# A change to a kernel

A Trainium2 kernel in raw Bass. Each change is traced through the code before it is run; then its result is given, and at the end why.

## The inputs

From the reference program:

~~~python
kernel_name = 'mk_conv_attn_hybrid_d2_conv_nchw256_r4_a270c8'
~~~

The reference program's inputs, by name, type and shape:

~~~text
x: float32 [4, 64, 16, 16]
L0_conv_ln2d_w: float32 [64]
L0_conv_ln2d_b: float32 [64]
L0_conv_inproj_w: float32 [64, 64]
L0_conv_inproj_b: float32 [64]
L0_conv_dw2d_w: float32 [64, 3, 3]
L0_conv_dw2d_b: float32 [64]
L0_conv_ssm_ln_w: float32 [64]
L0_conv_ssm_ln_b: float32 [64]
L0_conv_ssm_in_w: float32 [256, 64]
L0_conv_ssm_in_b: float32 [256]
L0_conv_ssm_dw_w: float32 [128, 3]
L0_conv_ssm_dw_b: float32 [128]
L0_conv_ssm_out_w: float32 [64, 128]
L0_conv_ssm_out_b: float32 [64]
L0_conv_outproj_w: float32 [64, 64]
L0_conv_outproj_b: float32 [64]
L1_attn_W_qkv: float32 [192, 64]
L1_attn_b_qkv: float32 [192]
L1_attn_kln_w: float32 [16, 1, 4]
L1_attn_kln_b: float32 [16, 1, 4]
L1_attn_vln_w: float32 [16, 1, 4]
L1_attn_vln_b: float32 [16, 1, 4]
L1_attn_W_proj: float32 [64, 64]
L1_attn_b_proj: float32 [64]
L1_ffn_Wg: float32 [64, 8]
L1_ffn_bg: float32 [8]
L1_ffn_W1: float32 [8, 64, 256]
L1_ffn_b1: float32 [8, 256]
L1_ffn_W2: float32 [8, 256, 64]
L1_ffn_b2: float32 [8, 64]
~~~

## The kernel

This version passes the check below. Parts that the changes do not touch are left out, as marked.

~~~python
from contextlib import ExitStack
import concourse.bass as bass
from concourse import mybir
F32 = mybir.dt.float32
F32R = mybir.dt.float32r
BF16 = mybir.dt.bfloat16
I32 = mybir.dt.int32
ALU = mybir.AluOpType
ACT = mybir.ActivationFunctionType
AX = mybir.AxisListType
LN_EPS_CONV = 1e-6
LN_EPS_TOKEN = 1e-5
STD_EPS_HEAD = 1e-5
TINY_VARIANCE = 1e-19
CLAMP = 1e4
# ... lines 16 to 19 left out
 V_OUT_B, V_Q_B, V_PROJ_B, V_KLN_W, V_KLN_B, V_SSM_DW) = range(16)
# ... lines 21 to 23 left out
def conv_attention_moe(nc: bass.Bass, a: dict, shapes: dict, out: bass.AP):
    B, C, H, W = shapes["x"]
    L = H * W
    P = 128
    PAIRS = B // 2
    T = L // P
    HID = shapes["L0_conv_ssm_in_w"][0] // 2
    HEADS, _, HC = shapes["L1_attn_kln_w"]
    E, _, FH = shapes["L1_ffn_W1"]
# ... lines 33 to 38 left out
    with ExitStack() as ctx:
        def sb(name, shape, dt=F32):
            return ctx.enter_context(nc.sbuf_tensor(name, shape, dt))
# ... lines 42 to 45 left out
        psT = ps("psT", [P, PAIRS, 512])
        psM = ps("psM", [P, PAIRS, 512])
        psA = ps("psA", [P, PAIRS, 512])
        psB = ps("psB", [P, PAIRS, 512])
# ... lines 50 to 62 left out
        proj_w = late[:, 4 * P:5 * P]
        outproj_dup = late[:, 5 * P:5 * P + C]
        kv_bias = late[:, 5 * P + C:7 * P + C]
        vln_w = late[:, 7 * P + C:8 * P + C]
        vln_b = late[:, 8 * P + C:9 * P + C]
        v_end = 9 * P + C
        gate_w = late[:, v_end:v_end + E]
        gate_b = late[:, v_end + E:v_end + 2 * E]
        warm = sb("warm", [P, P], BF16)
# ... lines 72 to 86 stand in the diff
        rev8 = sb("rev8", [P, E])
        center = sb("center", [P, P])
        mean_of = sb("mean_of", [P, P])
# ... lines 90 to 95 left out
        sout_w = sb("sout_w", [P, 3, P])
        sout_b = sb("sout_b", [P, 1])
# ... lines 98 to 105 stand in the diff
        mv = sb("mv", [P, PAIRS, 4, 2])
        cen_sq = sb("cen_sq", [P, PAIRS, L])
# ... lines 108 to 113 left out
        norm_d = sb("norm_d", [P, PAIRS, 2 * T, 2, C])
# ... lines 115 to 126 left out
        xa_c = sb("xa_c", [P, PAIRS, L])
        x1_xa = sb("x1_xa", [P, PAIRS, L])
        kv_sq = sb("kv_sq", [P, PAIRS, T, 2 * P])
        ss = sb("ss", [P, PAIRS, T * 4 * HEADS])
        ss_ln = sb("ss_ln", [P, PAIRS, T * 4 * HEADS])
# ... lines 132 to 146 stand in the diff
        xl = sb("xl", [P, PAIRS, 2 * L], F32R)
        lg = sb("lg", [P, PAIRS, 4, E])
# ... lines 149 to 164 left out
        gates_t = sb("gates_t", [P, PAIRS, T, 2, E])
# ... lines 166 to 170 left out
        part_sum = sb("part_sum", [P, 2, L])
        fin = sb("fin", [P, PAIRS, L])
# ... lines 173 to 184 stand in the diff
        Q = {n: [sem(f"{n}_{h}") for h in range(PAIRS)] for n in pair_names}
        def per_q(ap):
            return ap.rearrange("p (q l) -> p q l", q=2)
        def cols(i, n=1):
            return vec[:, i:i + n]
        def hidden_bank(c):
            return (psA, psB)[c % 2][:, c // 2 % 2, :]
        def copies_bank(h):
            return (psM, psT)[h][:, h, :]
# ... lines 194 to 197 left out
        def _(sp):
# ... lines 199 to 201 left out
            sp.dma_start(late[:, :], a["late"]).then_inc(S["late_in"], 16)
# ... lines 203 to 221 left out
        def _(pool):
            def identity():
                nc.gpsimd.memset(ident[:, :], 0.0).then_inc(S["ident0"], 1)
                pool.wait_ge(S["ident0"], 1)
                nc.gpsimd.affine_select(out=ident[:, :], in_=ident[:, :], compare_op=ALU.not_equal, fill=1.0, base=0,
                                        pattern=[[-1, P]], channel_multiplier=1).then_inc(S["ident_ok"], 1)
# ... lines 228 to 231 left out
            def borders_less_bias():
                pool.wait_ge(S["in_b_ok"], 1)
                pool.wait_ge(S["zeros_ok"], 1)
                for edge in (zpad[:, :, 0:H + 2:H + 1, :], zpad[:, :, 1:H + 1, 0:W + 2:W + 1]):
                    nc.gpsimd.tensor_scalar(edge, edge, in_b[:, 0:1], -1.0, ALU.add, ALU.mult).then_inc(S["border_ok"], 1)
            def ones_everywhere():
                nc.gpsimd.memset(ones[:, :], 1.0).then_inc(S["ones_ok"], 1)
# ... lines 239 to 245 stand in the diff
                               allow_small_or_imprecise_dtypes=True).then_inc(S["rev_ok"], 1)
            def mask_of_heads():
                hm = head_mask[:, :].rearrange("p (g d) -> p g d", d=HC)
                nc.gpsimd.memset(head_mask[:, :], 1.0 / L).then_inc(S["mask0"], 1)
                pool.wait_ge(S["mask0"], 1)
                nc.gpsimd.affine_select(out=hm, in_=hm, compare_op=ALU.is_ge, fill=0.0, base=0,
                                        pattern=[[-HC, P // HC], [0, HC]], channel_multiplier=1)\
                    .then_inc(S["mask1"], 1)
                pool.wait_ge(S["mask1"], 1)
                nc.gpsimd.affine_select(out=hm, in_=hm, compare_op=ALU.is_ge, fill=0.0, base=HC - 1,
                                        pattern=[[HC, P // HC], [0, HC]], channel_multiplier=-1)\
                    .then_inc(S["mask_ok"], 1)
            def ssm_out_weights():
                pool.wait_ge(S["early_in"], 16)
                pool.wait_ge(S["ssm_in"], 16)
                for tap, (fwd, bwd) in enumerate(((0, 2), (1, 1), (2, 0))):
                    for d, k in enumerate((fwd, bwd)):
                        nc.gpsimd.tensor_scalar(sout_w[:, tap, d * C:(d + 1) * C], sout_raw[:, d * C:(d + 1) * C],
                                                cols(V_SSM_DW + k), None, ALU.mult).then_inc(S["sout_w_ok"], 1)
            def wrap_columns(h):
                pool.wait_ge(S["u_ok"], 2 * h + 2)
                pool.wait_ge(S["zeros_ok"], 3)
                nc.gpsimd.tensor_copy(u_sb[:, h, :, 1:W], u_sb[:, h, :, L:L + W - 1]).then_inc(S["u_left"], 1)
                nc.gpsimd.tensor_copy(u_sb[:, h, :, L + W:L + 2 * W - 1],
                                      u_sb[:, h, :, W + 1:2 * W]).then_inc(S["u_right"], 1)
                pool.wait_ge(S["u_right"], h + 1)
# ... lines 272 to 281 left out
            def attention_residual(h):
                pool.wait_ge(S["x1_ok"], h + 1)
                pool.wait_ge(Q["c_norm"][h], 2)
                nc.gpsimd.tensor_tensor(x1_xa[:, h, :], x1[:, h, :], xa_c[:, h, :], ALU.add).then_inc(S["x1xa_ok"], 1)
                pool.wait_ge(S["x1xa_ok"], h + 1)
            def token_rsqrt(h):
                pool.wait_ge(Q["t2_mv"][h], 1)
                pool.wait_ge(S["half_ok"], 1)
                nc.gpsimd.tensor_scalar(var_eps[:, h, :], mv[:, h, :, 1], LN_EPS_TOKEN, None, ALU.add)\
                    .then_inc(S["vare_ok"], 1)
                pool.wait_ge(S["vare_ok"], h + 1)
                nc.gpsimd.tensor_tensor(rstd4[:, h, :], var_eps[:, h, :], minus_half[:, :], ALU.pow)\
                    .then_inc(Q["t2_rstd"][h], 1)
            def accumulate(i):
                h = i // (E // 2)
                pool.wait_ge(S["prod_ok"], 2 * i + 2)
                if i % (E // 2) == 0:
                    pool.wait_ge(S["t2_ok"], h + 1)
                    nc.gpsimd.tensor_tensor(acc[:, h, 0, :], t2[:, h, :], prod[:, 0, :], ALU.add).then_inc(S["acc_ok"], 1)
                    nc.gpsimd.tensor_copy(acc[:, h, 1, :], prod[:, 1, :]).then_inc(S["acc_ok"], 1)
                else:
                    pool.wait_ge(S["acc_ok"], 2 * i)
                    nc.gpsimd.tensor_tensor(acc[:, h, :, :], acc[:, h, :, :], prod[:, 2 * i % 4:2 * i % 4 + 2, :],
                                            ALU.add).then_inc(S["acc_ok"], 2)
# ... lines 306 to 308 left out
            zero_borders()
            borders_less_bias()
# ... lines 311 to 316 stand in the diff
            ones_beside_values()
            bad_dirs(1, 0)
# ... lines 319 to 334 left out
        def _(act):
            act.dma_start(early[:, :], a["early"]).then_inc(S["early_in"], 16)
            nc.scalar.preload_act_table_set("natural_log_exp_and_others")
            def center_squares(n, h):
                act.wait_ge(Q["cen_ps"][h], n + 1)
                nc.scalar.activation(cen_sq[:, h, :], psT[:, h, 0:L], ACT.Square).then_inc(Q["sq_ok"][h], 1)
            def rsqrt(n, h, eps):
                act.wait_ge(Q["var_ps"][h], n + 1)
                nc.scalar.activation(lnv[:, h, :], psT[:, h, L:2 * L], ACT.Ln, bias=eps).then_inc(Q["t_lnv"][h], 1)
# ... lines 344 to 360 left out
            def ssm_weights():
                act.wait_ge(S["ssm_in"], 16)
                act.wait_ge(S["early_in"], 16)
                nc.scalar.activation(ssm_w[:, :, :, :].rearrange("p g q o -> p (g q) o"), ssm_in[:, 0:4, :], ACT.Copy,
                                     scale=cols(V_LN1_W)).then_inc(S["ssm_w_ok"], 1)
            def ssm_biases():
# ... lines 367 to 369 left out
                nc.scalar.activation(ssm_b[:, 1:2], psB[:, 1, 1:2], ACT.Identity, bias=cols(V_SSM_G_B))\
# ... lines 371 to 373 left out
                nc.scalar.activation(sout_b0[:, :], psB[:, 1, 2:3], ACT.Identity, bias=cols(V_SSM_OUT_B))\
# ... lines 375 to 377 left out
                nc.scalar.mul(out_b[:, :], cols(V_OUT_B), 1.0 / CLAMP).then_inc(S["out_b_ok"], 1)
            def ssm_gate(h, q):
                act.wait_ge(S["ag_ps"], 2 * h + q + 1)
                act.wait_ge(S["ssm_nb_ok"], 1)
                nc.scalar.activation(gate_s[:, h, q, :], (psA, psB)[q][:, h, L:2 * L], ACT.Exp, bias=ssm_nb[:, :],
                                     scale=-1.0).then_inc(S["expg_ok"], 1)
                act.wait_ge(S["expg_ok"], 2 * h + q + 1)
                nc.scalar.activation(gate_s[:, h, q, :], gate_s[:, h, q, :], ACT.Ln, bias=1.0).then_inc(S["lng_ok"], 1)
                act.wait_ge(S["lng_ok"], 2 * h + q + 1)
                nc.scalar.activation(gate_s[:, h, q, :], gate_s[:, h, q, :], ACT.Exp, scale=-1.0)\
                    .then_inc(S["sig_ok"], 1)
            def w1_high(i):
                act.wait_ge(S["w1_in"], 16)
                nc.scalar.copy(w1_hl[:, 2 * i:2 * i + 2, :], w1_nat[:, 2 * i:2 * i + 2, :]).then_inc(S["w1h_ok"], 1)
            def gate_high():
                act.wait_ge(S["late_in"], 16)
# ... lines 394 to 400 stand in the diff
                nc.scalar.activation(dirs_sign[:, h, k, :], bank, ACT.Sign, bias=sout_b[:, 0:1],
                                     scale=1.0 / CLAMP).then_inc(S["dsign_ok"], 1)
            def conv_out(h):
                act.wait_ge(S["out_ps"], h + 1)
                act.wait_ge(S["out_b_ok"], 1)
                nc.scalar.activation(o_sb[:, h, :], psM[:, h, 0:L], ACT.Identity, bias=out_b[:, 0:1],
                                     scale=1.0 / CLAMP).then_inc(S["o_ok"], 1)
                nc.scalar.activation(o_sign[:, h, :], psM[:, h, 0:L], ACT.Sign, bias=out_b[:, 0:1],
                                     scale=1.0 / CLAMP).then_inc(S["osign_ok"], 1)
            def squares(h, t):
                act.wait_ge(S["kv_ps"], 2 * h + t + 1)
                nc.scalar.activation(kv_sq[:, h, t, :], (psA, psB)[t][:, h, 0:2 * P], ACT.Square)\
                             .then_inc(S["kvsq_ok"], 1)
            def head_rstd(h):
                act.wait_ge(S["ss_ok"], 2 * h + 2)
                nc.scalar.activation(ss_ln[:, h, :], ss[:, h, :], ACT.Ln, scale=1.0 / (HC - 1),
                                     bias=TINY_VARIANCE).then_inc(S["ssln_ok"], 1)
                act.wait_ge(S["ssln_ok"], h + 1)
                nc.scalar.activation(std[:, h, :], ss_ln[:, h, :], ACT.Exp, scale=0.5).then_inc(S["std_ok"], 1)
                act.wait_ge(S["std_ok"], h + 1)
# ... lines 421 to 426 stand in the diff
            def query_out(h):
                act.wait_ge(S["query_ps"], h + 1)
                nc.scalar.activation(query[:, h, :], psM[:, h, L:2 * L], ACT.Identity, bias=cols(V_Q_B))\
                             .then_inc(S["query_ok"], 1)
            def proj_gelu(h):
                act.wait_ge(S["p_ps"], h + 1)
                nc.scalar.activation(gelu_p[:, h, :], psM[:, h, 0:L], ACT.Gelu, bias=cols(V_PROJ_B))\
                             .then_inc(S["gelu_ok"], 1)
            def token_high(h):
                act.wait_ge(S["xdup_ps"], h + 1)
                nc.scalar.copy(xh[:, h, :], copies_bank(h)).then_inc(S["xh_ok"], 1)
            def hidden_gelu(n):
# ... lines 439 to 441 left out
                nc.scalar.activation(hs[:, n % RING, :], hidden_bank(n), ACT.Gelu,
                                     bias=cols(V_B1 + n % (E * CK))).then_inc(S["h_ok"], 1)
            def gate_tanh(h):
                act.wait_ge(S["ld_ok"], h + 1)
                nc.scalar.activation(th[:, h, :, :], ld[:, h, :, :], ACT.Tanh, scale=0.5).then_inc(S["th_ok"], 1)
# ... lines 447 to 470 left out
            w1_high(0)
            w1_high(1)
# ... lines 473 to 478 stand in the diff
            center_squares(2, 0)
            rsqrt(2, 0, LN_EPS_TOKEN)
# ... lines 481 to 487 left out
            query_out(0)
            w1_high(2)
# ... lines 490 to 495 stand in the diff
            nc.scalar.preload_act_table_set("gelu_and_others")
            query_out(1)
            token_high(0)
            hidden_gelu(0)
# ... lines 500 to 505 stand in the diff
            hidden_gelu(6)
            hidden_gelu(7)
# ... lines 508 to 535 left out
        def _(pe):
# ... lines 537 to 582 left out
            def convolution(h, first, last):
                if first == 0:
                    pe.wait_ge(S["z_ok"], h + 1)
                    pe.wait_ge(S["border_ok"], 2)
                for i in range(first, last):
                    dy, dx = divmod(PE_TAPS[i], 3)
                    pe.wait_ge(S["diag_ok"], i + 1)
                    m = nc.tensor.matmul(psA[:, h, 0:L].rearrange("p (y x) -> p y x", x=W), conv_diag[:, i, :],
                                         zpad[:, h, dy:dy + H, dx:dx + W], start=(i == 0), stop=(i == len(PE_TAPS) - 1))
                if last == len(PE_TAPS):
                    m.then_inc(S["conv_ps"], 1)
            def ssm_products(h):
                pe.wait_ge(Q["c_norm"][h], 1)
# ... lines 596 to 598 left out
                for g in (1, 0):
                    for q, bank in enumerate((psA, psB)):
                        rows = slice(q * C, (q + 1) * C)
                        m = nc.tensor.matmul(bank[:, h, g * L:(g + 1) * L], ssm_w[rows, g, q, :], norm_c[rows, h, :],
                                             start=True, stop=True)
                        if g == 0:
                            m.then_inc(S["ag_ps"], 1)
            def raster(h, q):
                pe.wait_ge(S["sout_w_ok"], 6)
                pe.wait_ge(S["zeros_ok"], 3)
                pe.wait_ge(S["u_ok"], 2 * h + q + 1)
                bank = psA[:, h, q * L:(q + 1) * L]
# ... lines 611 to 618 stand in the diff
                nc.tensor.matmul(bank, sout_w[:, 1, :], u_sb[:, h, :, W:W + L], start=True, stop=False)
                pe.wait_ge(S["u_left"], h + 1)
# ... lines 621 to 632 stand in the diff
                pe.wait_ge(S["dclean_ok"], 2 * h + k + 1)
                for q in range(2):
                    m = nc.tensor.matmul(psM[q * C:(q + 1) * C, h, 0:L], outproj_q[:, :],
# ... lines 636 to 638 left out
            def keys_values(h, t):
                bank = (psA, psB)[t]
                pe.wait_ge(S["kvb_part"], 7)
                pe.wait_ge(S["row_ok"], 1)
# ... lines 643 to 660 stand in the diff
                nc.tensor.transpose(psM[:, 1, L:L + P], q_w, ident[:, :]).then_inc(S["qwT_ps"], 1)
            def query_product(h):
                pe.wait_ge(Q["c_norm"][h], 2)
# ... lines 664 to 677 stand in the diff
                    for q in range(2):
                        src = norm_d[:, h, q * T + t, :, :].rearrange("p a c -> p (a c)")
                        m = nc.tensor.transpose(copies_bank(h)[:, (q * T + t) * P:(q * T + t + 1) * P], src, ident[:, :])
                m.then_inc(S["xdup_ps"], 1)
            def logits(h):
                pe.wait_ge(S["xh_ok"], h + 1)
                pe.wait_ge(S["xl_ok"], h + 1)
                pe.wait_ge(S["gatel_ok"], 1)
                for g in range(4):
                    for x_part in (xh, xl):
                        m = nc.tensor.matmul(psT[:, h, E * g:E * (g + 1)], x_part[:, h, g * P:(g + 1) * P], gate_hl[:, :],
                                             start=(x_part is xh), stop=(x_part is xl))
                m.then_inc(S["lg_ps"], 1)
            def hidden(n):
                h, e = divmod(n, E)
# ... lines 693 to 699 stand in the diff
                    c = CK * n + k
                    if c >= 4:
# ... lines 702 to 705 left out
            def output(n):
                bank, c0 = output_slot(n)
                if n == 0:
                    pe.wait_ge(S["w2_in"], 16)
                if n in (0, 2):
                    pe.wait_ge(S["gelu_ok"], n // 2 + 1)
                if n >= 4 and (n % 2 == 0 or n == 15):
                    pe.wait_ge(S["prod_ok"], 14 if n == 15 else n - 2)
                for k in range(CK):
                    s = CK * n + k
                    pe.wait_ge(S["h_ok"], s + 1)
                    for q in range(2):
                        m = nc.tensor.matmul(psM[q * C:(q + 1) * C, bank, c0:c0 + L], w2_sb[:, s % (E * CK), :],
                                             hs[:, s % RING, q * L:(q + 1) * L], start=(k == 0), stop=(k == CK - 1))
                m.then_inc(S["e_ps"], 1)
            def gate_rows(h):
                pe.wait_ge(S["gates_ok"], h + 1)
# ... lines 723 to 725 left out
                m.then_inc(S["rows_ps"], 1)
# ... lines 727 to 746 left out
            keep_clock(3, psB[:, 0, :])
            ssm_products(0)
            ssm_products(1)
            keep_clock(2, psT[:, 1, :])
            raster(0, 0)
            raster(0, 1)
# ... lines 753 to 758 stand in the diff
            column(1)
            centered(2, 0, x1)
            keep_clock(5, psT[:, 1, :])
            variance(2, 0)
            outproj_y(1)
            outproj(1, 0)
# ... lines 765 to 770 stand in the diff
            centered(2, 1, x1)
            keep_clock(2, psM[:, 1, :])
            variance(2, 1)
            keep_clock(5, psM[:, 1, :])
# ... lines 775 to 782 stand in the diff
            keep_clock(8, psB[:, 0, :])
# ... lines 784 to 790 stand in the diff
            hidden(2)
            logits(0)
# ... lines 793 to 827 left out
        def _(dve):
# ... lines 829 to 866 left out
            def normalised_copies(h):
                dve.wait_ge(Q["t2_rstd"][h], 1)
                for g in range(4):
                    t, q = divmod(g, 2)
                    src = psT[:, h, g * C:(g + 1) * C].unsqueeze(1).to_broadcast([P, 2, C])
# ... lines 872 to 876 left out
            def conv_tap(i, h):
# ... lines 878 to 881 left out
                if i == 0:
                    dve.wait_ge(S["early_in"], 16)
                    dve.wait_ge(S["z_ok"], h + 1)
                    dve.wait_ge(S["border_ok"], 2)
                    dve.wait_ge(S["convb_ok"], 1)
                    nc.vector.tensor_scalar(y, z, w, conv_b[:, :], ALU.mult, ALU.add).then_inc(Q["taps"][h], 1)
                else:
                    dve.wait_ge(Q["taps"][h], i)
                    nc.vector.scalar_tensor_tensor(out=y, in0=z, scalar=w, in1=y, op0=ALU.mult, op1=ALU.add)\
                        .then_inc(Q["taps"][h], 1)
            def conv_sum(h):
                dve.wait_ge(Q["taps"][h], len(dve_taps))
                dve.wait_ge(S["conv_ps"], h + 1)
                nc.vector.tensor_tensor(y_sb[:, h, :], psA[:, h, 0:L], y_sb[:, h, :], ALU.add).then_inc(S["y_ok"], 1)
            by_head = kvT.rearrange("p (h d) -> p h d", d=HC)
            by_head_b = kv_bias.rearrange("p (h d) -> p h d", d=HC)
            def weight_sums():
                dve.wait_ge(S["late_in"], 16)
                nc.vector.tensor_scalar(outproj_q[:, :], outproj_dup, 0.25 * CLAMP, None, ALU.mult)\
                             .then_inc(S["outq_ok"], 1)
                nc.vector.tensor_reduce(kv_gsum[:, :], by_head, AX.X, ALU.add).then_inc(S["kvg_ok"], 1)
                nc.vector.tensor_reduce(kv_bsum[:, :], by_head_b, AX.X, ALU.add).then_inc(S["kvbg_ok"], 1)
            def gated_u(h, q):
                dve.wait_ge(S["ag_ps"], 2 * h + q + 1)
                dve.wait_ge(S["ssm_b_ok"], 2)
                dve.wait_ge(S["sig_ok"], 2 * h + q + 1)
                nc.vector.scalar_tensor_tensor(out=u_sb[:, h, q, W:W + L], in0=(psA, psB)[q][:, h, 0:L],
                                               scalar=ssm_b[:, 0:1], in1=gate_s[:, h, q, :], op0=ALU.add,
# ... lines 910 to 926 stand in the diff
                    nc.vector.tensor_tensor(kv_br[r:r + 32, :], kv_b[r:r + 32, :], kv_b3[r:r + 32, :], ALU.subtract)\
                        .then_inc(S["kvb_part"], 1)
                dve.wait_ge(S["kvb_part"], 3)
                for r in (32, 64):
                    nc.vector.tensor_copy(kv_b3[r:r + 32, :], kv_br[r:r + 32, :]).then_inc(S["kvb_part"], 1)
                dve.wait_ge(S["kvb_part"], 5)
                nc.vector.tensor_tensor(kv_br[64:96, :], kv_br[64:96, :], kv_b3[64:96, :], ALU.subtract)\
# ... lines 934 to 949 stand in the diff
                                        ALU.subtract).then_inc(S["gatel_ok"], 1)
            def w1_low(i):
                dve.wait_ge(S["w1h_ok"], i + 1)
                rows, experts = slice(C, P), slice(2 * i, 2 * i + 2)
                nc.vector.tensor_tensor(w1_hl[rows, experts, :], w1_nat[rows, experts, :],
                                        w1_hl[rows, experts, :].bitcast(F32), ALU.subtract).then_inc(S["w1l_ok"], 1)
            def clean_dirs(h, k):
                dve.wait_ge(S["dirs_ok"], 2 * h + k + 1)
                dve.wait_ge(S["dsign_ok"], 2 * h + k + 1)
# ... lines 959 to 974 left out
            def residual(h):
                dve.wait_ge(S["oclean_ok"], h + 1)
                dve.wait_ge(Q["x_in"][h], 16)
                nc.vector.scalar_tensor_tensor(out=x1[:, h, :], in0=o_sb[:, h, :], scalar=CLAMP, in1=x_sb[:, h, :],
                                               op0=ALU.mult, op1=ALU.add).then_inc(S["x1_ok"], 1)
            def square_sums(h, t):
                dve.wait_ge(S["kvsq_ok"], 2 * h + t + 1)
                per_head = 4 * HEADS
                nc.vector.tensor_reduce(ss[:, h, t * per_head:(t + 1) * per_head],
                                        kv_sq[:, h, t, :].rearrange("p (h d) -> p h d", d=HC), AX.X, ALU.add)\
                    .then_inc(S["ss_ok"], 1)
# ... lines 986 to 1013 stand in the diff
                nc.vector.tensor_tensor(t2[:, h, :], gelu_p[:, h, :], x1_xa[:, h, :], ALU.add).then_inc(S["t2_ok"], 1)
            def token_low(h):
                dve.wait_ge(S["xh_ok"], h + 1)
                nc.vector.tensor_tensor(xl[:, h, :], copies_bank(h), xh[:, h, :].bitcast(F32), ALU.subtract)\
                    .then_inc(S["xl_ok"], 1)
# ... lines 1019 to 1023 left out
            def over_e(ap):
                return ap.unsqueeze(2).to_broadcast([P, 4, E])
            rev = rev8[:, :].unsqueeze(1).to_broadcast([P, 4, E])
            def largest(h):
                dve.wait_ge(S["lg_ps"], h + 1)
                dve.wait_ge(S["rev_ok"], 1)
                chain(h, nc.vector.tensor_tensor(lg[:, h], psT[:, h, 0:4 * E].rearrange("p (g e) -> p g e", e=E),
                                                 gate_b.unsqueeze(1).to_broadcast([P, 4, E]), ALU.add))
                chain(h, nc.vector.tensor_reduce(m1[:, h], lg[:, h], AX.X, ALU.max))
                chain(h, nc.vector.tensor_tensor(eq1[:, h], lg[:, h], over_e(m1[:, h]), ALU.is_equal))
                chain(h, nc.vector.tensor_tensor(pr1[:, h], eq1[:, h], rev, ALU.mult))
# ... lines 1035 to 1040 left out
                nc.vector.tensor_tensor(m12[:, h], m1[:, h], m2[:, h], ALU.add).then_inc(S["m12_ok"], 1)
# ... lines 1042 to 1059 left out
            def gated(n):
                h, e = divmod(n, E)
                bank, c0 = output_slot(n)
# ... lines 1063 to 1084 left out
            def last_sum():
                dve.wait_ge(S["psum_ok"], 2)
                dve.wait_ge(S["prod_ok"], 16)
                nc.vector.tensor_tensor(fin[:, 1, :], part_sum[:, 1, :], prod[:, 3, :], ALU.add).then_inc(S["fin_ok"], 1)
# ... lines 1089 to 1106 left out
            normalise(1, 1, norm_c)
            kv_weights()
            gated_u(0, 0)
# ... lines 1110 to 1118 stand in the diff
            clean_out(0)
            residual(0)
            clean_dirs(1, 1)
            w1_low(0)
            normalise(2, 0, xa_c)
# ... lines 1124 to 1126 left out
            square_sums(0, 1)
            kv_scaled(0, 0)
            kv_scaled(0, 1)
# ... lines 1130 to 1136 stand in the diff
            stats(0)
            kv_scaled(1, 0)
            kv_scaled(1, 1)
# ... lines 1140 to 1146 stand in the diff
            largest(0)
            second(0)
# ... lines 1149 to 1176 left out
def lay_out(inputs):
# ... lines 1178 to 1185 left out
    heads, _, hc = v["L1_attn_kln_w"].shape
# ... lines 1187 to 1238 left out
~~~

## The check

Each version is built for the chip and then run in the instruction-level simulator with its race detector on. The run must end, and the outputs must be finite and agree with the reference within bounds. A version can fail by a data race, a semaphore race, a deadlock, NaN or inf, wrong values, a read of memory that it has not written, or a refusal by the build. The simulator fills memory that was never written with NaN and refuses most reads of bytes that still belong to an earlier tile.

## Change 1, to the kernel above

~~~diff
--- before.py
+++ after.py
@@ -72,15 +72,12 @@
         ident = sb("ident", [P, P])
         ones = sb("ones", [P, P])
         share = sb("share", [3 * 32, P], BF16)
-        kv_b3 = sb("kv_b3", [3 * 32, 2 * P], BF16)
-        kv_br = sb("kv_br", [3 * 32, 2 * P])
+        kv_b3 = sb("kv_b3", [3 * 32, 3 * P], BF16)
+        kv_br = sb("kv_br", [3 * 32, 3 * P])
         head_mask = sb("head_mask", [P, P])
         conv_diag = sb("conv_diag", [P, len(PE_TAPS), P])
-        ln_kv = sb("ln_kv", [P, P])
-        ln_v = sb("ln_v", [P, P])
-        ln_vb = sb("ln_vb", [P, P])
-        ln_kbv = sb("ln_kbv", [P, P])
-        kln_bL = sb("kln_bL", [P, 1])
+        kln_diag = sb("kln_diag", [P, 2, P])
+        kln_rows = sb("kln_rows", [P, 2, P])
         out_b = sb("out_b", [P, 1])
         sout_b0 = sb("sout_b0", [P, 1])
         minus_half = sb("minus_half", [P, 4])
@@ -98,8 +95,8 @@
         outproj_q = sb("outproj_q", [P, C])
         kv_gsum = sb("kv_gsum", [P, 4 * HEADS])
         kv_bsum = sb("kv_bsum", [P, 4 * HEADS])
-        kv_w = sb("kv_w", [P, 2 * P])
-        kv_b = sb("kv_b", [P, 2 * P])
+        kv_w = sb("kv_w", [P, 3 * P])
+        kv_b = sb("kv_b", [P, 3 * P])
         w1_hl = sb("w1_hl", [P, E, FH], F32R)
         gate_hl = sb("gate_hl", [P, E], F32R)
         st = sb("st", [P, PAIRS, 4, 6])
@@ -132,15 +129,12 @@
         std = sb("std", [P, PAIRS, T * 4 * HEADS])
         std_ln = sb("std_ln", [P, PAIRS, T * 4 * HEADS])
         rinv = sb("rinv", [P, PAIRS, T * 4 * HEADS])
-        kv_n = sb("kv_n", [P, PAIRS, T, 2 * P + 1])
-        k_sum = sb("k_sum", [P, PAIRS, 1])
+        kv_n = sb("kv_n", [P, PAIRS, T, 2, P + 1])
         heads1 = sb("heads1", [P, PAIRS, P])
-        heads2 = sb("heads2", [P, PAIRS, P])
-        heads3 = sb("heads3", [P, PAIRS, P])
         heads = sb("heads", [P, PAIRS, P])
         q_wT = sb("q_wT", [P, P])
         query = sb("query", [P, PAIRS, L])
-        ret = sb("ret", [P, PAIRS, L])
+        heads_proj = sb("heads_proj", [P, PAIRS, P])
         gelu_p = sb("gelu_p", [P, PAIRS, L])
         t2 = sb("t2", [P, PAIRS, L])
         xh = sb("xh", [P, PAIRS, 2 * L], F32R)
@@ -173,12 +167,12 @@
         names = """early_in ssm_in late_in w1_in w2_in
             warm_ok mean_ok center_ok zw_ps z_w_ok ident0 ident_ok zeros_ok border_ok tapsum_ok convb_ok mask0 mask1 mask_ok ones_ok row_ok rev_ok kvb_part half_ok
             in_w_ok inb_ps in_b_ok diag_ok ssm_w_ok ssmb_ps ssm_b_ok ssm_nb_ok sout_w_ok sout_b0_ok sout_b_ok
-            out_b_ok outq_ok kvg_ok kvw_ok qwT_ps qwT_ok kvbg_ok kvb_ok lnv_ok lnkv_ok w1h_ok w1l_ok gateh_ok gatel_ok
+            out_b_ok outq_ok kvg_ok kvw_ok qwT_ps qwT_ok kvbg_ok kvb_ok vvw_ok wv_ps klnd_ok kln_ps kln_ok w1h_ok w1l_ok gateh_ok gatel_ok
             h_ps h_ok e_ps prod_ok acc_ok psum_ok fin_ok out_done""".split()
-        once_per_pair = """vare_ok z_ps z_ok conv_ps y_ok ag_ps expg_ok lng_ok sig_ok u_ok u_left u_right dirs_ps dirs_ok dsign_ok
+        once_per_pair = """vare_ok z_ps z_ok conv_ps y_ok ag_ps expg_ok lng_ok sig_ok u_ok u_left u_right rast_ps col_ps dirs_ok dsign_ok
             dbad_ok dlim_ok dclean_ok out_ps o_ok osign_ok obad_ok olim_ok oclean_ok x1_ok x1xa_ok kv_ps
-            kvsq_ok ss_ok ssln_ok std_ok stdln_ok rinv_ok kvn_ok heads_ps ksum_ok h1_ok h2_ok h3_ok heads_ok
-            query_ps query_ok ret_ps ret_ok p_ps gelu_ok t2_ok xdup_ps xh_ok xl_ok lg_ps m12_ok ld_ok th_ok gates_ok rows_ps
+            kvsq_ok ss_ok ssln_ok std_ok stdln_ok rinv_ok kvn_ok heads_ps h1_ok heads_ok hp_ps hp_ok
+            query_ps query_ok p_ps gelu_ok t2_ok xdup_ps xh_ok xl_ok lg_ps m12_ok ld_ok th_ok gates_ok rows_ps
             rows_ok""".split()
         pair_names = "x_in cen_ps sq_ok var_ps t_lnv t_rstd c_norm t2T_ps t2_stats t2_mv t2_rstd t2_norm taps gate_chain rows_out wbc_in0 wbc_in1 wbc_in2 wbc_in3".split()
         S = {n: sem(n) for n in names + once_per_pair}
@@ -239,7 +233,12 @@
             def share_of_rows():
                 nc.gpsimd.memset(share[:, :], 1.0 / 32).then_inc(S["row_ok"], 1)
             def ones_beside_values():
-                nc.gpsimd.memset(kv_n[:, :, :, 2 * P:2 * P + 1], 1.0).then_inc(S["ones_ok"], 1)
+                nc.gpsimd.memset(kv_n[:, :, :, 0, P:P + 1], 1.0).then_inc(S["ones_ok"], 1)
+            def value_weights():
+                pool.wait_ge(S["kvw_ok"], 1)
+                nc.gpsimd.tensor_tensor(kv_w[:, 2 * P:3 * P], kv_w[:, P:2 * P], vln_w, ALU.mult).then_inc(S["vvw_ok"], 1)
+                pool.wait_ge(S["kvb_ok"], 1)
+                nc.gpsimd.tensor_tensor(kv_b[:, 2 * P:3 * P], kv_b[:, P:2 * P], vln_w, ALU.mult).then_inc(S["vvw_ok"], 1)
             def small_constants():
                 nc.gpsimd.memset(minus_half[:, :], -0.5).then_inc(S["half_ok"], 1)
                 nc.gpsimd.iota(rev8[:, :], pattern=[[-1, E]], base=E, channel_multiplier=0,
@@ -311,6 +310,7 @@
             mask_of_heads()
             ssm_out_weights()
             wrap_columns(0)
+            value_weights()
             bad_dirs(0, 0)
             bad_dirs(0, 1)
             wrap_columns(1)
@@ -394,7 +394,10 @@
                 nc.scalar.copy(gate_hl[:, :], gate_w).then_inc(S["gateh_ok"], 1)
             def ssm_out(h, k):
                 bank = (psA, psB)[k][:, h, :]
-                act.wait_ge(S["dirs_ps"], 2 * h + k + 1)
+                if k == 0:
+                    act.wait_ge(S["rast_ps"], 2 * h + 2)
+                else:
+                    act.wait_ge(S["col_ps"], h + 1)
                 act.wait_ge(S["sout_b_ok"], 1)
                 nc.scalar.activation(dirs[:, h, k, :], bank, ACT.Identity, bias=sout_b[:, 0:1],
                                      scale=1.0 / CLAMP).then_inc(S["dirs_ok"], 1)
@@ -421,6 +424,14 @@
                 nc.scalar.activation(std_ln[:, h, :], std[:, h, :], ACT.Ln, bias=STD_EPS_HEAD).then_inc(S["stdln_ok"], 1)
                 act.wait_ge(S["stdln_ok"], h + 1)
                 nc.scalar.activation(rinv[:, h, :], std_ln[:, h, :], ACT.Exp, scale=-1.0).then_inc(S["rinv_ok"], 1)
+            def key_norm_diagonals():
+                act.wait_ge(S["early_in"], 16)
+                act.wait_ge(S["ident_ok"], 1)
+                nc.scalar.activation(kln_diag[:, 0, :], ident[:, :], ACT.Copy, scale=cols(V_KLN_W)).then_inc(S["klnd_ok"], 1)
+                nc.scalar.activation(kln_diag[:, 1, :], ident[:, :], ACT.Copy, scale=cols(V_KLN_B)).then_inc(S["klnd_ok"], 1)
+            def heads_with_projection(h):
+                act.wait_ge(S["hp_ps"], h + 1)
+                nc.scalar.copy(heads_proj[:, h, :], psT[:, h, L:L + P]).then_inc(S["hp_ok"], 1)
             def query_weights():
                 act.wait_ge(S["qwT_ps"], 1)
                 nc.scalar.copy(q_wT[:, :], psM[:, 1, L:L + P]).then_inc(S["qwT_ok"], 1)
@@ -473,6 +484,7 @@
             ssm_out(0, 0)
             ssm_out(0, 1)
             ssm_out(1, 0)
+            key_norm_diagonals()
             query_weights()
             conv_out(0)
             ssm_out(1, 1)
@@ -490,6 +502,7 @@
             w1_high(3)
             squares(1, 0)
             squares(1, 1)
+            heads_with_projection(0)
             proj_gelu(0)
             nc.scalar.preload_act_table_set("natural_log_exp_and_others")
             head_rstd(1)
@@ -500,6 +513,7 @@
             hidden_gelu(1)
             hidden_gelu(2)
             hidden_gelu(3)
+            heads_with_projection(1)
             proj_gelu(1)
             hidden_gelu(4)
             hidden_gelu(5)
@@ -611,8 +625,7 @@
                 nc.tensor.matmul(bank, sout_w[:, 1, :], u_sb[:, h, q, W:W + L], start=True, stop=False)
                 nc.tensor.matmul(bank[:, 1:L], sout_w[:, 0, :], u_sb[:, h, q, W:W + L - 1], start=False, stop=False)
                 m = nc.tensor.matmul(bank[:, 0:L - 1], sout_w[:, 2, :], u_sb[:, h, q, W + 1:W + L], start=False, stop=True)
-                if q == 1:
-                    m.then_inc(S["dirs_ps"], 1)
+                m.then_inc(S["rast_ps"], 1)
             def column(h):
                 pe.wait_ge(S["u_ok"], 2 * h + 2)
                 bank = per_q(psB[:, h, :])
@@ -621,12 +634,13 @@
                 nc.tensor.matmul(bank, sout_w[:, 0, :], u_sb[:, h, :, 0:L], start=False, stop=False)
                 pe.wait_ge(S["u_right"], h + 1)
                 nc.tensor.matmul(bank, sout_w[:, 2, :], u_sb[:, h, :, 2 * W:2 * W + L], start=False,
-                                 stop=True).then_inc(S["dirs_ps"], 1)
+                                 stop=True).then_inc(S["col_ps"], 1)
             def outproj_y(h):
                 pe.wait_ge(S["late_in"], 16)
                 pe.wait_ge(S["y_ok"], h + 1)
                 if h == 1:
                     pe.wait_ge(S["qwT_ok"], 1)
+                    pe.wait_ge(S["kln_ok"], 1)
                 nc.tensor.matmul(psM[:, h, 0:L], outproj_w, y_sb[:, h, :], start=True, stop=False)
             def outproj(h, k):
                 pe.wait_ge(S["outq_ok"], 1)
@@ -643,18 +657,35 @@
                 pe.wait_ge(Q["c_norm"][h], 2)
                 pe.wait_ge(S["kvw_ok"], 1)
                 pe.wait_ge(S["dsign_ok"], 2 * h + t + 1)
-                nc.tensor.matmul(bank[:, h, 0:2 * P], share[:, :], kv_b3[:, :], start=True, stop=False)
-                nc.tensor.matmul(bank[:, h, 0:2 * P], xa_c[:, h, t * P:(t + 1) * P], kv_w[:, :],
+                nc.tensor.matmul(bank[:, h, 0:2 * P], share[:, :], kv_b3[:, 0:2 * P], start=True, stop=False)
+                nc.tensor.matmul(bank[:, h, 0:2 * P], xa_c[:, h, t * P:(t + 1) * P], kv_w[:, 0:2 * P],
                                  start=False, stop=True).then_inc(S["kv_ps"], 1)
+            def weighted_values(h):
+                pe.wait_ge(S["kvb_part"], 7)
+                pe.wait_ge(S["row_ok"], 1)
+                pe.wait_ge(Q["c_norm"][h], 2)
+                pe.wait_ge(S["vvw_ok"], 2)
+                for t in range(T):
+                    dst = psT[:, h, t * P:(t + 1) * P]
+                    nc.tensor.matmul(dst, share[:, :], kv_b3[:, 2 * P:3 * P], start=True, stop=False)
+                    m = nc.tensor.matmul(dst, xa_c[:, h, t * P:(t + 1) * P], kv_w[:, 2 * P:3 * P], start=False, stop=True)
+                m.then_inc(S["wv_ps"], 1)
             def head_products(h):
                 pe.wait_ge(S["ones_ok"], 2)
+                pe.wait_ge(S["late_in"], 16)
                 for t in range(T):
-                    pe.wait_ge(S["kvn_ok"], 2 * h + t + 1)
-                    nc.tensor.matmul(psA[:, h, L:L + P + 1], kv_n[:, h, t, 0:P], kv_n[:, h, t, P:2 * P + 1],
-                                     start=(t == 0), stop=(t == T - 1))
-                    m = nc.tensor.matmul(psT[:, h, 0:P], ones[:, :], kv_n[:, h, t, P:2 * P],
-                                         start=(t == 0), stop=(t == T - 1))
+                    pe.wait_ge(S["kvn_ok"], 4 * h + 2 * t + 2)
+                    nc.tensor.matmul(psA[:, h, L:L + P + 1], kv_n[:, h, t, 1, 0:P], kv_n[:, h, t, 0, :],
+                                     start=(t == 0), stop=False)
+                    m = nc.tensor.matmul(psA[:, h, L:L + P + 1], vln_b, kv_n[:, h, t, 0, :],
+                                         start=False, stop=(t == T - 1))
                 m.then_inc(S["heads_ps"], 1)
+            def key_norm_rows():
+                pe.wait_ge(S["klnd_ok"], 2)
+                pe.wait_ge(S["mask_ok"], 1)
+                pe.wait_ge(S["qwT_ok"], 1)
+                nc.tensor.matmul(psM[:, 1, L:2 * L], head_mask[:, :], kln_diag[:, :, :].rearrange("p a d -> p (a d)"),
+                                 start=True, stop=True).then_inc(S["kln_ps"], 1)
             def query_transpose():
                 pe.wait_ge(S["late_in"], 16)
                 pe.wait_ge(S["ident_ok"], 1)
@@ -664,14 +695,18 @@
                 pe.wait_ge(S["qwT_ok"], 1)
                 nc.tensor.matmul(psM[:, h, L:2 * L], q_wT[:, :], xa_c[:, h, :], start=True, stop=True)\
                              .then_inc(S["query_ps"], 1)
-            def retrieval(h):
+            def projection_of_input(h):
+                pe.wait_ge(Q["c_norm"][h], 2)
+                pe.wait_ge(S["query_ok"], h + 1)
+                nc.tensor.matmul(psM[:, h, 0:L], proj_w, xa_c[:, h, :], start=True, stop=False)
+            def projected_heads(h):
                 pe.wait_ge(S["heads_ok"], h + 1)
+                nc.tensor.matmul(psT[:, h, L:L + P], heads[:, h, :], proj_w, start=True, stop=True).then_inc(S["hp_ps"], 1)
+            def projection(h):
+                pe.wait_ge(S["hp_ok"], h + 1)
                 pe.wait_ge(S["query_ok"], h + 1)
-                nc.tensor.matmul(psA[:, h, 0:L], heads[:, h, :], query[:, h, :], start=True, stop=True)\
-                             .then_inc(S["ret_ps"], 1)
-            def projection(h):
-                pe.wait_ge(S["ret_ok"], h + 1)
-                nc.tensor.matmul(psM[:, h, 0:L], proj_w, ret[:, h, :], start=True, stop=True).then_inc(S["p_ps"], 1)
+                nc.tensor.matmul(psM[:, h, 0:L], heads_proj[:, h, :], query[:, h, :], start=False, stop=True)\
+                             .then_inc(S["p_ps"], 1)
             def token_copies(h):
                 for t in range(T):
                     pe.wait_ge(Q["t2_norm"][h], t + 1 if h == 0 else T)
@@ -693,7 +728,7 @@
                 if h == 0 and e % 2 == 0:
                     pe.wait_ge(S["w1l_ok"], e // 2 + 1)
                 if n <= 1:
-                    pe.wait_ge(S["ret_ok"], n + 1)
+                    pe.wait_ge(S["heads_ok"], n + 1)
                     pe.wait_ge(S["dsign_ok"], 2 * n + 2)
                 pe.wait_ge(S["xl_ok"], h + 1)
                 for k in range(CK):
@@ -753,6 +788,7 @@
             column(0)
             raster(1, 0)
             raster(1, 1)
+            key_norm_rows()
             outproj_y(0)
             outproj(0, 0)
             outproj(0, 1)
@@ -765,6 +801,7 @@
             outproj(1, 1)
             keep_clock(1, psT[:, 1, :])
             query_product(0)
+            weighted_values(0)
             keys_values(0, 0)
             keys_values(0, 1)
             keep_clock(2, psT[:, 1, :])
@@ -775,8 +812,10 @@
             head_products(0)
             keys_values(1, 0)
             keys_values(1, 1)
-            retrieval(0)
+            projection_of_input(0)
+            projected_heads(0)
             query_product(1)
+            weighted_values(1)
             projection(0)
             keep_clock(4, psB[:, 0, :])
             t2_to_tokens(0)
@@ -784,7 +823,8 @@
             head_products(1)
             token_copies(0)
             keep_clock(4, psB[:, 0, :])
-            retrieval(1)
+            projection_of_input(1)
+            projected_heads(1)
             hidden(0)
             hidden(1)
             projection(1)
@@ -910,17 +950,18 @@
                                                op1=ALU.mult).then_inc(S["u_ok"], 1)
             def kv_weights():
                 dve.wait_ge(S["kvg_ok"], 1)
-                nc.vector.scalar_tensor_tensor(out=kv_w[:, :].rearrange("p (h d) -> p h d", d=HC),
+                nc.vector.scalar_tensor_tensor(out=kv_w[:, 0:2 * P].rearrange("p (h d) -> p h d", d=HC),
                                                in0=kv_gsum[:, :].unsqueeze(2).to_broadcast([P, 4 * HEADS, HC]),
                                                scalar=-1.0 / HC, in1=by_head, op0=ALU.mult, op1=ALU.add)\
                                                             .then_inc(S["kvw_ok"], 1)
                 dve.wait_ge(S["kvbg_ok"], 1)
-                nc.vector.scalar_tensor_tensor(out=kv_b[:, :].rearrange("p (h d) -> p h d", d=HC),
+                nc.vector.scalar_tensor_tensor(out=kv_b[:, 0:2 * P].rearrange("p (h d) -> p h d", d=HC),
                                                in0=kv_bsum[:, :].unsqueeze(2).to_broadcast([P, 4 * HEADS, HC]),
                                                scalar=-1.0 / HC, in1=by_head_b, op0=ALU.mult, op1=ALU.add)\
                                                             .then_inc(S["kvb_ok"], 1)
             def kv_bias_parts():
                 dve.wait_ge(S["kvb_ok"], 1)
+                dve.wait_ge(S["vvw_ok"], 2)
                 nc.vector.tensor_copy(kv_b3[:, :], kv_b[0:96, :]).then_inc(S["kvb_part"], 1)
                 dve.wait_ge(S["kvb_part"], 1)
                 for r in (32, 64):
@@ -934,16 +975,10 @@
                     .then_inc(S["kvb_part"], 1)
                 dve.wait_ge(S["kvb_part"], 6)
                 nc.vector.tensor_copy(kv_b3[64:96, :], kv_br[64:96, :]).then_inc(S["kvb_part"], 1)
-            def ln_weights():
-                dve.wait_ge(S["mask_ok"], 1)
-                dve.wait_ge(S["late_in"], 16)
-                dve.wait_ge(S["early_in"], 16)
-                nc.vector.tensor_tensor(ln_v[:, :], head_mask[:, :], vln_w, ALU.mult).then_inc(S["lnv_ok"], 1)
-                nc.vector.tensor_tensor(ln_vb[:, :], head_mask[:, :], vln_b, ALU.mult).then_inc(S["lnkv_ok"], 1)
-                nc.vector.tensor_scalar(kln_bL[:, :], cols(V_KLN_B), float(L), None, ALU.mult).then_inc(S["lnkv_ok"], 1)
-                dve.wait_ge(S["lnv_ok"], 1)
-                nc.vector.tensor_scalar(ln_kv[:, :], ln_v[:, :], cols(V_KLN_W), None, ALU.mult).then_inc(S["lnkv_ok"], 1)
-                nc.vector.tensor_scalar(ln_kbv[:, :], ln_v[:, :], cols(V_KLN_B), None, ALU.mult).then_inc(S["lnkv_ok"], 1)
+            def key_norm_copy():
+                dve.wait_ge(S["kln_ps"], 1)
+                nc.vector.tensor_copy(kln_rows[:, :, :].rearrange("p a d -> p (a d)"), psM[:, 1, L:2 * L])\
+                    .then_inc(S["kln_ok"], 1)
             def gate_low():
                 dve.wait_ge(S["gateh_ok"], 1)
                 nc.vector.tensor_tensor(gate_hl[C:P, :], gate_w[C:P, :], gate_hl[C:P, :].bitcast(F32),
@@ -986,28 +1021,21 @@
             def kv_scaled(h, t):
                 dve.wait_ge(S["rinv_ok"], h + 1)
                 per_head = 4 * HEADS
-                nc.vector.tensor_tensor(kv_n[:, h, t, 0:2 * P].rearrange("p (h d) -> p h d", d=HC),
-                                        (psA, psB)[t][:, h, 0:2 * P].rearrange("p (h d) -> p h d", d=HC),
-                                        rinv[:, h, t * per_head:(t + 1) * per_head].unsqueeze(2)
-                                        .to_broadcast([P, per_head, HC]), ALU.mult).then_inc(S["kvn_ok"], 1)
+                r0 = t * per_head
+                for a, src in enumerate(((psA, psB)[t][:, h, 0:P], psT[:, h, t * P:(t + 1) * P])):
+                    if a == 1:
+                        dve.wait_ge(S["wv_ps"], h + 1)
+                    nc.vector.tensor_tensor(kv_n[:, h, t, a, 0:P].rearrange("p (h d) -> p h d", d=HC),
+                                            src.rearrange("p (h d) -> p h d", d=HC),
+                                            rinv[:, h, r0 + a * per_head // 2:r0 + (a + 1) * per_head // 2].unsqueeze(2)
+                                            .to_broadcast([P, per_head // 2, HC]), ALU.mult).then_inc(S["kvn_ok"], 1)
             def head_matrix(h):
                 dve.wait_ge(S["heads_ps"], h + 1)
-                dve.wait_ge(S["lnkv_ok"], 4)
-                nc.vector.tensor_scalar(k_sum[:, h, :], psA[:, h, L + P:L + P + 1], cols(V_KLN_W), kln_bL[:, :], ALU.mult, ALU.add)\
-                    .then_inc(S["ksum_ok"], 1)
-                nc.vector.tensor_tensor(heads1[:, h, :], psA[:, h, L:L + P], ln_kv[:, :], ALU.mult).then_inc(S["h1_ok"], 1)
-                nc.vector.tensor_tensor(heads3[:, h, :], psT[:, h, 0:P], ln_kbv[:, :], ALU.mult).then_inc(S["h3_ok"], 1)
-                dve.wait_ge(S["ksum_ok"], h + 1)
+                dve.wait_ge(S["kln_ok"], 1)
+                nc.vector.tensor_tensor(heads1[:, h, :], psA[:, h, L:L + P], kln_rows[:, 0, :], ALU.mult).then_inc(S["h1_ok"], 1)
                 dve.wait_ge(S["h1_ok"], h + 1)
-                nc.vector.scalar_tensor_tensor(out=heads2[:, h, :], in0=ln_vb[:, :], scalar=k_sum[:, h, :],
-                                               in1=heads1[:, h, :], op0=ALU.mult, op1=ALU.add).then_inc(S["h2_ok"], 1)
-                dve.wait_ge(S["h2_ok"], h + 1)
-                dve.wait_ge(S["h3_ok"], h + 1)
-                nc.vector.tensor_tensor(heads[:, h, :], heads2[:, h, :], heads3[:, h, :], ALU.add)\
-                             .then_inc(S["heads_ok"], 1)
-            def with_query_input(h):
-                dve.wait_ge(S["ret_ps"], h + 1)
-                nc.vector.tensor_tensor(ret[:, h, :], psA[:, h, 0:L], xa_c[:, h, :], ALU.add).then_inc(S["ret_ok"], 1)
+                nc.vector.scalar_tensor_tensor(out=heads[:, h, :], in0=kln_rows[:, 1, :], scalar=psA[:, h, L + P:L + P + 1],
+                                               in1=heads1[:, h, :], op0=ALU.mult, op1=ALU.add).then_inc(S["heads_ok"], 1)
             def tokens_after_attention(h):
                 dve.wait_ge(S["gelu_ok"], h + 1)
                 dve.wait_ge(S["x1xa_ok"], h + 1)
@@ -1110,9 +1138,9 @@
             gated_u(0, 1)
             gated_u(1, 0)
             gate_low()
-            ln_weights()
             gated_u(1, 1)
             kv_bias_parts()
+            key_norm_copy()
             clean_dirs(0, 0)
             clean_dirs(0, 1)
             clean_dirs(1, 0)
@@ -1130,7 +1158,6 @@
             normalise(2, 1, xa_c)
             head_matrix(0)
             w1_low(1)
-            with_query_input(0)
             square_sums(1, 0)
             square_sums(1, 1)
             tokens_after_attention(0)
@@ -1140,7 +1167,6 @@
             normalised_copies(0)
             head_matrix(1)
             token_low(0)
-            with_query_input(1)
             w1_low(2)
             w1_low(3)
             tokens_after_attention(1)
~~~

### Trace

1. Hunks in order.
 - Buffers: kv_b3, kv_br, kv_w and kv_b grow to 3P columns. ln_* and kln_bL give way to kln_diag and kln_rows. kv_n becomes [P,PAIRS,T,2,P+1]. heads2, heads3, ret and k_sum go, and heads_proj arrives.
 - Semaphores: dirs_ps splits into rast_ps and col_ps. vvw_ok, wv_ps, klnd_ok, kln_ps, kln_ok, hp_ps and hp_ok are new.
 - Pool: the ones column moves, and value_weights follows wrap_columns(0).
 - ACT: ssm_out waits change; key_norm_diagonals and heads_with_projection are added.
 - PE: raster and column increments, the outproj_y wait, weighted_values, head_products, key_norm_rows, projection_of_input, projected_heads, projection and the hidden wait.
 - DVE: kv_weights slices, kv_bias_parts wait, key_norm_copy, kv_scaled, head_matrix; ln_weights and with_query_input go.

2. Is the algebra kept? The old heads was [k,v]; the new product has `kv_n[:, h, t, 1, 0:P]` (values times vln_w) as stationary operand and keys plus a ones column as moving, so psA[v,k] = sum v·k. The `vln_b` matmul adds b[v] times the sum of k. Column P gets sum v + 2·128·b = sum v + L·b, L being 256 (T = 2, matching kln's L:2L against 2P). kln_rows[v,0,k] = head_mask[k,v]·w[k], and the mask is symmetric. The last op adds mask·kln_b[k] times column P. Expanding the old four terms gives the same sum, provided rows of vln_b are equal, which the old `head_mask * vln_b` form already implied.

3. Projection: `heads` as stationary with proj_w moving gives heads_proj[k,o] = sum over v. That as stationary against query gives out[o,l], and `proj_w, xa_c` supplies the residual formerly added into ret. The results agree.

4. Weighted value bytes. value_weights waits kvw_ok and then kvb_ok. Does it see vln_w loaded? DVE waited `late_in` in weight_sums before kvg_ok, and kv_weights waits kvg_ok, so kvw_ok carries that order. kv_bias_parts waits `vvw_ok` 2 before copying all 384 columns of kv_b. The r loops use full column slices, so kv_b3's third part is built too. Pool works on SBUF fp32 here, with no PSUM operand.

5. Can that new DVE-on-Pool wait deadlock? Pool reaches value_weights after wrap_columns(0), which needs u_ok 2. DVE supplies it from gated_u(0,0) and (0,1), both ahead of kv_bias_parts. kv_weights precedes those too. The chain ends at instructions already issued.

6. rast_ps runs 1,2,3,4 over raster(0,0), (0,1), (1,0), (1,1). ssm_out(0,0) waits 2 and ssm_out(1,0) waits 4. col_ps is 1 for column(0), 2 for column(1). All increments are attached to PE matmuls, which complete in program order by the Trainium skill's TensorE page, so no other increment can meet a wait early.

7. key_norm_rows waits klnd_ok 2, mask_ok 1, qwT_ok 1. ACT gives klnd_ok after ssm_out(1,0), whose raster(1,1) is earlier on PE, then runs query_weights. query_transpose is not among the printed calls between raster(0,0) and outproj_y(1), which already waited qwT_ok, so it was issued before. DVE key_norm_copy comes after gated_u(1,1), which feeds raster(1,1); no cycle. Bank psM[1]: query weights are read before (qwT_ok), and outproj_y(1) waits kln_ok before overwriting.

8. weighted_values(h) writes psT[:, h, 0:256]. That bank held centred and variance results; `Q["c_norm"][h]` 2 follows their reads. The second t's start=True clears bits of the bank, but the first group is finished, and its data stays. DVE reads after wv_ps h+1. For h=1, keep_clock writes to psT[1] come earlier in PE order, none after.

9. kvn_ok counts: two per kv_scaled, so h=0 gives 2,4 and h=1 gives 6,8. head_products waits 4h+2t+2 = 2,4,6,8. At the first, the psA[0] read is complete; kv_scaled(0,1) may still read psB[0] and psT[0], neither of which head_products now writes. The group in psA[h], columns 256..384, runs four matmuls with one start and nothing else between on that bank. The ones column is awaited by `ones_ok` 2.

10. rinv slices: for a=0, r0 to r0+2·HEADS; for a=1 the next 2·HEADS. They match keys and values.

11. head_matrix: heads1 has one PSUM tensor input. The second op takes a PSUM [P,1] pointer scalar beside SBUF tensors; the skill's PSUM page says pointer scalars are outside the one-PSUM-input limit. heads waits h1_ok, so heads_ok also covers the first psA read. Hidden(0) and hidden(1) therefore overwrite psA[n] safely with `heads_ok` n+1 in place of ret_ok, psB being covered through kvn_ok.

12. Does anything clear the open group in psM[h] between projection_of_input and projection? A start there would make the later matmul overwrite, as the PSUM page states. For h=0 the matmuls between are projected_heads(0) in psT[0], query_product(1) in psM[1], weighted_values(1) in psT[1]: bank psM[0] is untouched. For h=1 there are projected_heads(1) in psT[1] and hidden(0), hidden(1) in psA/psB. The opening matmul waits query_ok h+1, so the ACT read of columns L:2L is finished.

13. projected_heads writes psT[h, L:L+P] after heads_ok, hence after every kv_scaled read. ACT copies it, and projection waits hp_ok. t2_to_tokens needs gelu and so comes later.

14. ACT order: heads_with_projection(0) follows squares(1,1), whose keys_values(1,1) PE issues earlier. heads_with_projection(1) follows hidden_gelu(3); PE issues projected_heads(1), hidden(0), hidden(1), and then projection(1) waits hp_ok 2. hidden(0) needs token_low(0), which DVE runs after head_matrix(1). query_out(1) precedes token_high(0), satisfying projection_of_input(1). No cycle appears.

15. Space shrinks: in bytes per partition, kv_b3 +256, kv_br, kv_w, kv_b +512 each, kln pair replaces the four P-wide ln buffers evenly, heads2/heads3 −2048, ret −2048, heads_proj +1024. Removed ln_weights waits on mask, late and early reappear in key_norm_rows, head_products and key_norm_diagonals.

16. Weighing: no fault was found. The riskiest new access is the split group in psM[h] across projection_of_input and projection; the printed PE call order with hidden() in psA/psB closes it. The forecast is a pass, with some residue for omitted lines.

Verdict before the run: it passes the check (chance of passing: 88 in 100).

### Result

The version passed the check.

## Why change 1 passed

A near version failed with a data race:

~~~text
PsumBankConflict: PSUM bank conflict (core 0): Activation READ(psA) and the earlier PE WRITE(psA) both use PSUM bank 4, partitions 0-31, and nothing orders them: the earlier instruction is PE instruction #89 and engine Activation is only synchronized with PE instructions through #87.
Prior Instruction I-653 :  PE Matmult out=[dt.float32@psA_set+256:[[1024, 128], [1, 128]]] in=[dt.float32@kv_w_set+256:[[384, 128], [1, 128]], dt.float32@xa_c_set:[[512, 128], [1, 128]]] start_tensor_calc=False stop_tensor_calc=True tile_size=(128, 128) tile_position=(0, 0)  update:S[kv_ps]++1
[cut]
~~~

From that version to this one (the hunks that bear on the fault; 6 others are left out):

~~~diff
--- before.py
+++ after.py
@@ -412,5 +412,5 @@
                                      scale=1.0 / CLAMP).then_inc(S["osign_ok"], 1)
             def squares(h, t):
-                act.wait_ge(S["kv_ps"], 4 * h + 2 * t + 1)
+                act.wait_ge(S["kv_ps"], 2 * h + t + 1)
                 nc.scalar.activation(kv_sq[:, h, t, :], (psA, psB)[t][:, h, 0:2 * P], ACT.Square)\
                              .then_inc(S["kvsq_ok"], 1)
@@ -657,18 +657,26 @@
                 pe.wait_ge(Q["c_norm"][h], 2)
                 pe.wait_ge(S["kvw_ok"], 1)
+                pe.wait_ge(S["dsign_ok"], 2 * h + t + 1)
+                nc.tensor.matmul(bank[:, h, 0:2 * P], share[:, :], kv_b3[:, 0:2 * P], start=True, stop=False)
+                nc.tensor.matmul(bank[:, h, 0:2 * P], xa_c[:, h, t * P:(t + 1) * P], kv_w[:, 0:2 * P],
+                                 start=False, stop=True).then_inc(S["kv_ps"], 1)
+            def weighted_values(h):
+                pe.wait_ge(S["kvb_part"], 7)
+                pe.wait_ge(S["row_ok"], 1)
+                pe.wait_ge(Q["c_norm"][h], 2)
                 pe.wait_ge(S["vvw_ok"], 2)
-                pe.wait_ge(S["dsign_ok"], 2 * h + t + 1)
-                for c0, c1 in ((0, 2 * P), (2 * P, 3 * P)):
-                    nc.tensor.matmul(bank[:, h, c0:c1], share[:, :], kv_b3[:, c0:c1], start=True, stop=False)
-                    nc.tensor.matmul(bank[:, h, c0:c1], xa_c[:, h, t * P:(t + 1) * P], kv_w[:, c0:c1],
-                                     start=False, stop=True).then_inc(S["kv_ps"], 1)
+                for t in range(T):
+                    dst = psT[:, h, t * P:(t + 1) * P]
+                    nc.tensor.matmul(dst, share[:, :], kv_b3[:, 2 * P:3 * P], start=True, stop=False)
+                    m = nc.tensor.matmul(dst, xa_c[:, h, t * P:(t + 1) * P], kv_w[:, 2 * P:3 * P], start=False, stop=True)
+                m.then_inc(S["wv_ps"], 1)
             def head_products(h):
                 pe.wait_ge(S["ones_ok"], 2)
                 pe.wait_ge(S["late_in"], 16)
                 for t in range(T):
-                    pe.wait_ge(S["kvn_ok"], 2 * h + t + 1)
-                    nc.tensor.matmul(psT[:, h, 0:P + 1], kv_n[:, h, t, 1, 0:P], kv_n[:, h, t, 0, :],
+                    pe.wait_ge(S["kvn_ok"], 4 * h + 2 * t + 2)
+                    nc.tensor.matmul(psA[:, h, L:L + P + 1], kv_n[:, h, t, 1, 0:P], kv_n[:, h, t, 0, :],
                                      start=(t == 0), stop=False)
-                    m = nc.tensor.matmul(psT[:, h, 0:P + 1], vln_b, kv_n[:, h, t, 0, :],
+                    m = nc.tensor.matmul(psA[:, h, L:L + P + 1], vln_b, kv_n[:, h, t, 0, :],
                                          start=False, stop=(t == T - 1))
                 m.then_inc(S["heads_ps"], 1)
@@ -1010,19 +1020,20 @@
                     .then_inc(S["ss_ok"], 1)
             def kv_scaled(h, t):
-                dve.wait_ge(S["kv_ps"], 4 * h + 2 * t + 2)
                 dve.wait_ge(S["rinv_ok"], h + 1)
                 per_head = 4 * HEADS
-                halves = (psA, psB)[t][:, h, :].rearrange("p (a d) -> p a d", a=2)[:, :, 0:P]
-                nc.vector.tensor_tensor(kv_n[:, h, t, :, 0:P].rearrange("p a (h d) -> p a h d", d=HC),
-                                        halves.rearrange("p a (h d) -> p a h d", d=HC),
-                                        rinv[:, h, t * per_head:(t + 1) * per_head]
-                                        .rearrange("p (a h) -> p a h", a=2).unsqueeze(3)
-                                        .to_broadcast([P, 2, per_head // 2, HC]), ALU.mult).then_inc(S["kvn_ok"], 1)
+                r0 = t * per_head
+                for a, src in enumerate(((psA, psB)[t][:, h, 0:P], psT[:, h, t * P:(t + 1) * P])):
+                    if a == 1:
+                        dve.wait_ge(S["wv_ps"], h + 1)
+                    nc.vector.tensor_tensor(kv_n[:, h, t, a, 0:P].rearrange("p (h d) -> p h d", d=HC),
+                                            src.rearrange("p (h d) -> p h d", d=HC),
+                                            rinv[:, h, r0 + a * per_head // 2:r0 + (a + 1) * per_head // 2].unsqueeze(2)
+                                            .to_broadcast([P, per_head // 2, HC]), ALU.mult).then_inc(S["kvn_ok"], 1)
             def head_matrix(h):
                 dve.wait_ge(S["heads_ps"], h + 1)
                 dve.wait_ge(S["kln_ok"], 1)
-                nc.vector.tensor_tensor(heads1[:, h, :], psT[:, h, 0:P], kln_rows[:, 0, :], ALU.mult).then_inc(S["h1_ok"], 1)
+                nc.vector.tensor_tensor(heads1[:, h, :], psA[:, h, L:L + P], kln_rows[:, 0, :], ALU.mult).then_inc(S["h1_ok"], 1)
                 dve.wait_ge(S["h1_ok"], h + 1)
-                nc.vector.scalar_tensor_tensor(out=heads[:, h, :], in0=kln_rows[:, 1, :], scalar=psT[:, h, P:P + 1],
+                nc.vector.scalar_tensor_tensor(out=heads[:, h, :], in0=kln_rows[:, 1, :], scalar=psA[:, h, L + P:L + P + 1],
                                                in1=heads1[:, h, :], op0=ALU.mult, op1=ALU.add).then_inc(S["heads_ok"], 1)
             def tokens_after_attention(h):
~~~

The easiest place to break was the PSUM bank that ACT reads in `squares`. In the near version `keys_values` looped over `((0, 2 * P), (2 * P, 3 * P))`, so each call wrote `bank` with four matmuls and raised `kv_ps` twice. `squares` waited only `4 * h + 2 * t + 1`, which for h = 0, t = 0 is 1, the first increment.

The message names the later matmul. Its output `psA_set+256` is 128 columns from 256, with `kv_w_set+256` as operand. It is PE #89, and ACT is synchronized only through #87. ACT's read of columns 0:256 is in the same bank, so disjoint columns do not help: the PSUM page guards by bank × quadrant, not by address. The message does not print the ACT instruction; `squares(0, 0)` is the likely one.

Here `keys_values` writes only `0:2 * P` and raises `kv_ps` once, on its last matmul. `squares` waits `2 * h + t + 1`, so 1, 2, 3, 4 each mean that bank is finished. The weighted values go to `psT[:, h, t * P:(t + 1) * P]` under their own `wv_ps`, which `kv_scaled` awaits. `head_products` returns to psA only at `kvn_ok` 2 (h = 0), which follows `squares` through `rinv_ok`.

The trace in hindsight. The forecast was right. Steps 8 and 9 decided it: they followed `wv_ps`, the psT bank and the `kvn_ok` counts 2, 4, 6, 8. They recount correctly, but neither named the ACT read in `squares` or counted `kv_ps`, which is the bank conflict of the near run. The reason for the pass is thus only partly covered.



Step 7 (where `query_transpose` is issued) and step 13 (`t2_to_tokens`) rested on left-out lines. The pass settles, in the simulator, the deadlock doubts of steps 5, 7 and 14, the open group in psM of step 12, and the new PSUM pointer scalar of step 11. Behaviour on a chip: not run.

To carry over. When a matmul group is added to a PSUM bank and quadrant that another engine reads, check that the reader's wait counts that group's last write, even if the reader's own columns were finished earlier, or that the added group waits for the read, as `key_norm_rows` waits `qwT_ok`.
